# A change to a kernel

A Trainium2 kernel in raw Bass. Each change is traced through the code before it is run; then its result is given, and at the end why.

## The inputs

The reference program's inputs, by name, type and shape:

~~~text
x: float32 [4, 512, 256]
cond_1024: float32 [4, 256]
L0_cond_adaln_mamba_w: float32 [256, 768]
L0_cond_adaln_mamba_b: float32 [768]
L0_cond_adaln_mlp_w: float32 [256, 768]
L0_cond_adaln_mlp_b: float32 [768]
L0_cond_mlp_w1: float32 [256, 512]
L0_cond_mlp_w2: float32 [256, 512]
L0_cond_mlp_w3: float32 [512, 256]
L0_cond_fwd_in_w: float32 [256, 1024]
L0_cond_fwd_xproj_w: float32 [512, 640]
L0_cond_fwd_dt_bias: float32 [512]
L0_cond_fwd_A_log: float32 [512, 64]
L0_cond_fwd_D: float32 [512]
L0_cond_fwd_out_w: float32 [512, 256]
L0_cond_bwd_in_w: float32 [256, 1024]
L0_cond_bwd_xproj_w: float32 [512, 640]
L0_cond_bwd_dt_bias: float32 [512]
L0_cond_bwd_A_log: float32 [512, 64]
L0_cond_bwd_D: float32 [512]
L0_cond_bwd_out_w: float32 [512, 256]
L1_cond_mat_qkv_w: float32 [768, 256]
L1_cond_q_bias: float32 [256]
L1_cond_v_bias: float32 [256]
L1_cond_scale_mul: float32 [1, 16, 1, 1]
L1_cond_proj_w: float32 [256, 256]
L1_cond_proj_b: float32 [256]
L1_cond_ada_w: float32 [1536, 256]
L1_cond_ada_b: float32 [1536]
L1_cond_fc1_w: float32 [1024, 256]
L1_cond_fc1_b: float32 [1024]
L1_cond_fc2_w: float32 [256, 1024]
L1_cond_fc2_b: float32 [256]
~~~

## The kernel

This version passes the check below. Parts that the changes do not touch are left out, as marked.

~~~python
from contextlib import ExitStack
import concourse.bass as bass
from concourse import mybir
F32 = mybir.dt.float32
BF16 = mybir.dt.bfloat16
ALU = mybir.AluOpType
ACT = mybir.ActivationFunctionType
AX = mybir.AxisListType
P = 128
B = 4
L = 512
D = 256
DI = 512
NS = 64
HID = 512
FF = 1024
H = 16
HD = D // H
TT = L // P
KD = D // P
KI = DI // P
KH = HID // P
KF = FF // P
LANE = 32
HG = P // LANE
NG = H // HG
STEPS = TT * NG
UNITS = TT * H
LEAD = 22
S_BANKS = 3
T_BANKS = 3
PAIR = 2
PAIRS = KI // PAIR
ROWS = 4
TURNS = NS // ROWS
HALF = ROWS // 2
SLOTS = 2
CREDIT = SLOTS * PAIRS
WEIGH_CREDIT = HALF * PAIRS + 1
EPS_MAMBA = 1e-5
EPS_LN = 1e-6
EPS_NORM = 1e-12
MAX_SCALE_MUL = 4.605170185988092
SHIFT, SCALE = 0, 1
GATE_MAMBA, GATE_MLP, GAMMA1, GAMMA2 = range(4)
Q_BIAS, V_BIAS, PROJ_B, FC2_B = range(4)
INPUTS = {
# ... lines 48 to 55 left out
    "dt_b": [P, 2, KI],
    "a_log": [P, 2, KI, NS],
    "d_skip": [P, 2, KI],
    "out_w": [P, 2, KI, D],
    "w12": [P, 2, KD, HID],
    "w3": [P, KH, D],
    "qkv_w": [P, KD, 3 * D],
    "row_b": [4, D],
    "scale_mul": [1, H],
    "proj_w": [P, NG, D],
    "fc1_w": [P, KD, FF],
    "fc1_b": [P, KF],
    "fc2_w": [P, KF, D],
}
def build(nc, inp, out):
    ctx = ExitStack()
    with ctx:
        def sb(name, shape, dtype=F32):
            return ctx.enter_context(nc.sbuf_tensor(name, shape, dtype))
        def sem(name):
            return ctx.enter_context(nc.semaphore(name))
        ident = sb("ident", [P, P])
# ... lines 78 to 81 left out
        gate = sb("gate", [P, B, 4, D])
# ... lines 83 to 92 left out
        d_skip = sb("d_skip", [P, 2, KI])
        d_diag = sb("d_diag", [P, 2, KI, P])
        out_w = sb("out_w", [P, 2, KI, D])
        w3 = sb("w3", [P, KH, D])
        qkv_w = sb("qkv_w", [P, KD, 3 * D])
        row_b = sb("row_b", [P, 4, D])
        scale_mul = sb("scale_mul", [P, H])
        scale_cap = sb("scale_cap", [P, H])
        q_scale = sb("q_scale", [P, H])
        proj_w = sb("proj_w", [P, NG, D])
        fc1_b = sb("fc1_b", [P, KF])
        fc2_w = sb("fc2_w", [P, KF, D])
        x_in = sb("x_in", [P, TT, D])
        x_ssm = sb("x_ssm", [P, TT, D])
        x_mlp = sb("x_mlp", [P, TT, D])
        x_att = x_ssm
        x_out = x_mlp
        stats = sb("stats", [P, TT, 6])
        mean_var = sb("mean_var", [P, TT, 2])
# ... lines 112 to 115 left out
        h_t = sb("h_t", [P, KD, L])
# ... lines 117 to 127 left out
        c_spill = nc.dram_tensor("c_spill", [2 * B, TURNS, 2, HALF * L], F32).ap()
        state = states[:, 0:KI, :]
        log_part = state
        y_tok = y_gated[:, :, :, :].rearrange("p a k l -> p a (k l)").rearrange("p a (t c) -> p a t c", c=DI)
        y_chan = states[:, :, :].rearrange("p (a k) l -> p a k l", a=2)
        inflow_tok = [x[:].rearrange("p k l -> p (k l)").rearrange("p (t c) -> p t c", c=DI) for x in (xs, dtx)]
        mod_w = y_gated[:, :, :, :].rearrange("p a k l -> p (a k l)").rearrange("p (k i w d) -> p k i w d", k=KD, i=4, w=2)
        gate_w = log_part[:, :, :].rearrange("p k l -> p (k l)").rearrange("p (k g d) -> p k g d", k=KD, g=4)
        gate_b = c_rows[:, 0, :, :].rearrange("p a (g d) -> p (a g) d", d=D)
        b_tok = sb("b_tok", [P, TT, NS])
        gated = x_norm
        head_sum = sb("head_sum", [P, P])
        qk = xs[:, :, :]
        qk_sq = state[:, :, :]
        v_ones = silu_z[:].rearrange("p k (h e) -> p k h e", e=LANE)
        qk_pad = scan_in[:, :, :].rearrange("p r l -> p (r l)").rearrange("p (t g c) -> p t g c", t=TT, g=2 * NG)
        norm_sq = sb("norm_sq", [P, TT, 2 * H])
        norm = sb("norm", [P, TT, 2 * H])
        norm_max = sb("norm_max", [P, TT, 2 * H])
        norm_inv = sb("norm_inv", [P, TT, 2 * H])
        q_t = dt[:, :, :]
        k_t = dtx[:, :, :]
        probs_t = [y_gated[:, i // KI, i % KI, :] for i in range(2 * KI)] + [states[:, KI + i, :] for i in range(KI)]
        o_lanes = dtx_tok
        sum_inv = h_t
        biased = dt[:, 0:2, :].rearrange("p r l -> p (r l)").rearrange("p (t d) -> p t d", d=D)
        silu_a = log_part[:, :, :]
        ab = xs[:, :, :]
        gelu_h = y_gated[:, :, :, :].rearrange("p a k l -> p (a k) l")
        turned_pairs = [ctx.enter_context(nc.psum_tensor(f"turned{h}", [P, PAIR, L], F32)) for h in range(PAIRS)]
        banks = [turned_pairs[k // PAIR][:, k % PAIR, :] for k in range(KI)]
        banks += [ctx.enter_context(nc.psum_tensor(f"bank{i}", [P, 512], F32))[:] for i in range(KI, 8)]
        first_loaded = sem("first_loaded")
        ssm_loaded = sem("ssm_loaded")
# ... lines 162 to 220 left out
        res_mm = sem("res_mm")
        res_biased = sem("res_biased")
        res_gated = sem("res_gated")
# ... lines 224 to 238 left out
        qk_t_ready = sem("qk_t_ready")
        scores_mm = sem("scores_mm")
        neg_ready = sem("neg_ready")
        q_max_turned = sem("q_max_turned")
        q_max_ready = sem("q_max_ready")
        scores_t_mm = sem("scores_t_mm")
        probs_t_ready = sem("probs_t_ready")
        pv_mm = sem("pv_mm")
        lanes_ready = sem("lanes_ready")
        sums_spread = sem("sums_spread")
        sum_inv_ready = sem("sum_inv_ready")
        o_ready = sem("o_ready")
        pads_zero = sem("pads_zero")
        head_sum_ready = sem("head_sum_ready")
        fc1_mm = sem("fc1_mm")
        fc1_ready = sem("fc1_ready")
        FIRST = ["cond", "mod_w", "mod_b", "gate_w", "gate_b"]
        SSM = ["dt_b", "a_log", "d_skip", "out_w"]
        REST = ["w3", "qkv_w", "row_b", "scale_mul", "proj_w", "fc1_b", "fc2_w"]
        home = dict(cond=cond[:], mod_w=mod_w, mod_b=mod_b[:], gate_w=gate_w, gate_b=gate_b, in_w0=in_w0[:], in_w1=in_w0[:], xproj_w0=xproj_w0[:],
                    xproj_w1=xproj_w0[:],                    dt_b=dt_b[:], a_log=a_log[:], d_skip=d_skip[:], out_w=out_w[:], w12=w12, w3=w3[:], qkv_w=qkv_w[:],
                    row_b=row_b[:], scale_mul=scale_mul[:], proj_w=proj_w[:], fc1_w=fc1_w[:], fc1_b=fc1_b[:], fc2_w=fc2_w[:])
        ROW_INPUTS = ("gate_b", "row_b", "scale_mul")
        def load(eng, name, signal):
            if name[-1] in "01":
                src = inp[name[:-1]][int(name[-1])]
            else:
                src = inp[name].partition_broadcast(P) if name in ROW_INPUTS else inp[name]
            if name == "scale_mul":
                src = inp[name][0, :].partition_broadcast(P)
            eng.dma_start(home[name], src).then_inc(signal, 16)
        def slot_pair(ring, j, h):
            at = (j % SLOTS) * KI + h * PAIR
            return ring[:, at:at + PAIR, :]
        def flat(pair, time):
            return pair.rearrange("p k l -> p (k l)")[:, time]
        RES = 4
# ... lines 276 to 280 left out
        def _(sp):
            sp.sem_inc(out_stored, 16)
            for name in FIRST:
                load(sp, name, first_loaded)
            sp.dma_start(x_in[:], x_rows[0]).then_inc(x_loaded, 16)
            load(sp, "in_w0", in0_loaded)
            load(sp, "xproj_w0", xproj0_loaded)
            for name in SSM:
                load(sp, name, ssm_loaded)
            for name in REST:
                load(sp, name, rest_loaded)
            def spread_rows(n):
                with sp.Fori(0, TURNS) as m:
                    for half in range(2):
                        row = n * NS + m * ROWS + half * HALF
                        sp.wait_ge(weighed, (row - HALF) * PAIRS + WEIGH_CREDIT)
                        sp.dma_start(c_rows[:, half, :, :].rearrange("p j l -> p (j l)"),
                                     c_spill[n, bass.ds(m, 1), half, :].partition_broadcast(P)).then_inc(c_loaded[half], 16)
            def spill(n):
                sp.wait_ge(c_t_ready, n + 1)
                sp.dma_start(c_spill[bass.ds(n, 1)].rearrange("a m h (j l) -> (a m h j) l", l=L), c_t[:]).then_inc(c_spilled, 16)
                sp.wait_ge(c_spilled, (n + 1) * 16)
            def turns(b, last):
                spill(b * 2)
                sp.wait_ge(b_tok_mm, b * 2 + 1)
                load(sp, "in_w1", in0_loaded)
                load(sp, "xproj_w1", xproj0_loaded)
                spread_rows(b * 2)
                spill(b * 2 + 1)
                sp.wait_ge(b_tok_mm, b * 2 + 2)
                load(sp, "w12", w12_loaded)
                sp.dma_start(fc1_w[:], inp["fc1_w"]).then_inc(fc1_loaded, 16)
                spread_rows(b * 2 + 1)
                if not last:
                    sp.wait_ge(res_ready, (b * RES + 1) * 2)
                    sp.dma_start(x_in[:], x_rows[b + 1]).then_inc(x_loaded, 16)
                    sp.wait_ge(mlp_mm, (b + 1) * 2 * KH)
                    load(sp, "xproj_w0", xproj0_loaded)
                    sp.wait_ge(fc1_mm, (b + 1) * KF)
                    load(sp, "in_w0", in0_loaded)
                sp.wait_ge(res_ready, (b * RES + RES) * 2)
                sp.dma_start(out_rows[b], x_out[:]).then_inc(out_stored, 16)
            with sp.Fori(0, B - 1) as b:
                turns(b, False)
            turns(B - 1, True)
            sp.wait_ge(out_stored, 16 * (B + 1))
        @block.gpsimd
        def _(pool):
            pool.memset(ident[:], 0.0).then_inc(ident_zero, 1)
            pool.wait_ge(ident_zero, 1)
            pool.affine_select(out=ident[:], in_=ident[:], compare_op=ALU.not_equal, fill=1.0, base=0,
                               pattern=[[-1, P]], channel_multiplier=1).then_inc(ident_ready, 1)
            pool.wait_ge(ident_ready, 1)
            pool.wait_ge(ssm_loaded, 16 * len(SSM))
            for d in range(2):
                for k in range(KI):
                    pool.tensor_scalar(d_diag[:, d, k, :], ident[:], d_skip[:, d, k:k + 1], None,
                                       ALU.mult).then_inc(diag_ready, 1)
            for i in range(HG):
                lane = i * LANE + HD
                pool.tensor_copy(head_sum[:, i * LANE:(i + 1) * LANE],
                                 ident[:, lane:lane + 1].to_broadcast([P, LANE])).then_inc(head_sum_ready, 1)
            pool.sem_inc(weighed, WEIGH_CREDIT)
            with pool.Fori(0, B) as b:
                for d in range(2):
                    n = b * 2 + d
                    for k in range(KI):
                        pool.wait_ge(dt_ready, n * KI + k + 1)
                        pool.tensor_tensor(dtx[:, k, :], dt[:, k, :], xs[:, k, :], ALU.mult).then_inc(dtx_ready, 1)
                    pool.wait_ge(dtx_ready, (n + 1) * KI)
                    pool.sem_inc(wait_over, 1)
                    with pool.Fori(0, TURNS) as m:
                        for j in range(ROWS):
                            row = n * NS + m * ROWS + j
                            pool.wait_ge(c_loaded[j // HALF], (n * TURNS + m + 1) * 16)
                            c_row = c_rows[:, j // HALF, j % HALF, :].unsqueeze(1).to_broadcast([P, PAIR, L])
                            for h in range(PAIRS):
                                pair = slot_pair(states, j, h)
                                pool.wait_ge(scanned, row * PAIRS + h + 1 + CREDIT)
                                pool.tensor_tensor(pair, pair, c_row, ALU.mult).then_inc(weighed, 1)
                pool.wait_ge(y_ready, (b + 1) * 2 * TT)
                pool.sem_inc(wait_over, 1)
                pool.memset(qk_pad[:], 0.0).then_inc(pads_zero, 1)
                pool.wait_ge(pads_zero, b + 1)
                pool.sem_inc(wait_over, 1)
                key_lanes = qk_pad[:, :, NG:2 * NG, :].rearrange("p t g (h e) -> p t (g h) e", e=LANE)
                pool.memset(key_lanes[:, :, :, HD:HD + 1], -1.0).then_inc(pads_ready, 1)
                pool.memset(v_ones[:], 1.0).then_inc(ones_ready, 1)
                for t in range(TT):
                    pool.wait_ge(qk_ready, b * TT + t + 1)
                    pool.tensor_tensor(qk_sq[:, t, :], qk[:, t, :], qk[:, t, :], ALU.mult).then_inc(sq_ready, 1)
                for g in range(NG - 1):
                    pool.wait_ge(lanes_ready, b * NG + g + 1)
                    pool.wait_ge(sum_inv_ready, b * NG + g + 1)
                    pool.tensor_tensor(o_lanes[:, g, :], o_lanes[:, g, :], sum_inv[:, g % 2, :],
                                       ALU.mult).then_inc(o_ready, 1)
        @block.scalar
        def _(act):
            act.wait_ge(first_loaded, 16 * len(FIRST))
            act.activation(silu_cond[:], cond[:], ACT.Silu).then_inc(cond_ready, 1)
            act.wait_ge(ssm_loaded, 16 * len(SSM))
            act.activation(a_exp[:], a_log[:], ACT.Exp).then_inc(a_exp_done, 1)
            act.wait_ge(cap_ready, 1)
            act.activation(q_scale[:], scale_cap[:], ACT.Exp).then_inc(q_scale_ready, 1)
            def ln(b, i):
                n = b * 4 + i
                act.wait_ge(ln_var, n + 1)
                act.activation(std[:], var_eps[:], ACT.Sqrt).then_inc(ln_std, 1)
                act.wait_ge(ln_turned, n + 1)
                act.activation(h_t[:, 1, :], banks[1], ACT.Identity, bias=mod[:, i, SHIFT, 1, bass.ds(b, 1)],
                               scale=mod[:, i, SCALE, 1, bass.ds(b, 1)]).then_inc(ln_ready, 1)
# ... lines 392 to 396 left out
            with act.Fori(0, B) as b:
                ln(b, 0)
                for d in range(2):
# ... lines 400 to 405 left out
                    for k in range(KI):
                        at = n * KI + k + 1
                        act.wait_ge(dt_relu, at)
                        act.activation(log_part[:, k, :], banks[k], ACT.Abs,
                                       bias=dt_b[:, d, k:k + 1]).then_inc(dt_abs, 1)
                        act.wait_ge(dt_abs, at)
                        act.activation(log_part[:, k, :], log_part[:, k, :], ACT.Exp, scale=-1.0).then_inc(dt_exp, 1)
                        act.wait_ge(dt_exp, at)
                        act.activation(log_part[:, k, :], log_part[:, k, :], ACT.Ln, bias=1.0).then_inc(dt_log, 1)
                    act.wait_ge(b_tok_mm, n + 1)
                    act.activation(b_tok[:].rearrange("p t s -> p (t s)"), banks[KI + 1][:, 0:TT * NS],
                                   ACT.Copy).then_inc(b_tok_ready, 1)
                    for t in range(TT):
                        act.wait_ge(dtx_turned, n * TT + t + 1)
                        act.activation(dtx_tok[:, t, :], banks[t], ACT.Copy).then_inc(dtx_tok_ready, 1)
                    act.wait_ge(b_tok_ready, n + 1)
                    act.wait_ge(dtx_tok_ready, (n + 1) * TT)
# ... lines 423 to 437 left out
                for k in range(KI):
                    act.wait_ge(y_turned, b * 2 * KI + k + 1)
                    act.activation(y_chan[:, 0, k, :], banks[k], ACT.Copy).then_inc(y_chan_act, 1)
                for k in range(KI // 2):
                    act.wait_ge(y_turned, b * 2 * KI + KI + k + 1)
                    act.activation(y_chan[:, 1, k, :], banks[KI + k], ACT.Copy).then_inc(y_chan_act, 1)
                ln(b, 1)
                for m in range(KH):
# ... lines 446 to 450 left out
                for i in range(0, 2 * NG, 2):
                    act.wait_ge(qk_turned, b * 2 * NG + i + 1)
                    to = q_t[:, i, :] if i < NG else k_t[:, i - NG, :]
                    act.activation(to, banks[i], ACT.Copy).then_inc(qk_t_ready, 1)
                def q_max(g):
                    act.wait_ge(q_max_turned, b * NG + g + 1)
                    act.activation(q_t[:, g, :], banks[6], ACT.Copy).then_inc(q_max_ready, 1)
                def lanes(g):
                    act.wait_ge(pv_mm, (b * NG + g + 1) * TT)
                    act.activation(o_lanes[:, g, :], banks[7], ACT.Copy).then_inc(lanes_ready, 1)
                q_max(0)
                for v in range(UNITS):
                    g, at = v // STEPS, v % STEPS
                    act.wait_ge(scores_t_mm, b * UNITS + v + 1)
                    if v >= len(probs_t):
                        act.wait_ge(pv_mm, b * NG * TT + (v - len(probs_t)) // HG + 1)
                    act.activation(probs_t[v % len(probs_t)], banks[S_BANKS + v % T_BANKS], ACT.Exp,
                                   scale=-1.0).then_inc(probs_t_ready, 1)
                    if g and at == HG:
                        lanes(g - 1)
                    if g + 1 < NG and at == STEPS - 3:
                        q_max(g + 1)
                lanes(NG - 1)
                ln(b, 3)
                for m in range(KF):
                    act.wait_ge(fc1_mm, b * KF + m + 1)
                    act.activation(gelu_h[:, m, :], banks[m], ACT.Gelu, bias=fc1_b[:, m:m + 1]).then_inc(fc1_ready, 1)
        @block.tensor
        def _(pe):
            pe.wait_ge(ident_ready, 1)
            pe.wait_ge(first_loaded, 16 * len(FIRST))
            pe.wait_ge(cond_ready, 1)
            pe.sem_inc(inflow_turned, CREDIT)
# ... lines 484 to 498 left out
                        pe.wait_ge(gate_ready, u - 3)
                    for kc in range(KD):
                        last = pe.matmul(banks[1 + u % 4][:, 0:D], c[:, kc, b:b + 1].to_broadcast([P, P]),
                                         gate_w[:, kc, g, :], start=(kc == 0), stop=(kc == KD - 1))
                    last.then_inc(gate_mm, 1)
            pe.wait_ge(gate_ready, 4 * B)
            pe.wait_ge(mod_ready, 2)
            pe.wait_ge(ssm_loaded, 16 * len(SSM))
            pe.wait_ge(diag_ready, 2 * KI)
            pe.wait_ge(head_sum_ready, HG)
            def ln(b, i):
                n = b * 4 + i
                for t in range(TT):
                    pe.wait_ge(ln_norm, n * TT + t + 1)
                    for f in range(KD):
                        last = pe.transpose(banks[f][:, t * P:(t + 1) * P], x_norm[:, t, f * P:(f + 1) * P], ident[:])
                last.then_inc(ln_turned, 1)
                pe.wait_ge(ln_ready, (n + 1) * KD)
            def turn_inflow(n, m, j, h):
                row = n * NS + m * ROWS + j
                pe.wait_ge(inflow_tok_ready, row + 1)
                pe.wait_ge(scanned, (row - 1) * PAIRS + h + 1 + CREDIT)
                for k in range(h * PAIR, (h + 1) * PAIR):
                    for t in range(TT):
                        last = pe.transpose(banks[k][:, t * P:(t + 1) * P], inflow_tok[j % SLOTS][:, t, k * P:(k + 1) * P],
                                            ident[:])
                last.then_inc(inflow_turned, 1)
            def sum_up(n, m, j, h):
                row = n * NS + m * ROWS + j
                pe.wait_ge(weighed, row * PAIRS + h + 1 + WEIGH_CREDIT)
                for k in range(h * PAIR, (h + 1) * PAIR):
                    for t in range(TT):
                        last = pe.matmul(banks[KI + t][:, k * P:(k + 1) * P], states[:, (j % SLOTS) * KI + k, t * P:(t + 1) * P],
                                         ident[:], is_transpose=True, start=False, stop=True, skip_group_check=True)
                last.then_inc(summed, 1)
            def row_step(n, m, j, first=False, last=False):
                if not last:
                    turn_inflow(n, m + (j + 1) // ROWS, (j + 1) % ROWS, 0)
                if not first:
                    sum_up(n, m + (j - 1) // ROWS, (j - 1) % ROWS, 1)
                if not last:
                    turn_inflow(n, m + (j + 1) // ROWS, (j + 1) % ROWS, 1)
                sum_up(n, m, j, 0)
            def residual_rows(lhs, rhs, steps):
                for t in range(TT):
                    for c in range(steps):
                        last = pe.matmul(banks[t // 2][:, (t % 2) * D:(t % 2 + 1) * D], lhs(c, t), rhs(c),
                                         start=(c == 0), stop=(c == steps - 1))
                    if t % 2:
                        last.then_inc(res_mm, 1)
            with pe.Fori(0, B) as b:
                ln(b, 0)
# ... lines 551 to 612 left out
                for d in range(2):
                    for k in range(KI):
# ... lines 615 to 619 left out
                        for t in range(TT):
                            last = pe.matmul(banks[t][:, 0:D], y_chan[:, d, k, t * P:(t + 1) * P], out_w[:, d, k, :],
                                             start=(d == 0 and k == 0), stop=(d == 1 and k == KI - 1))
                            if d == 1 and k == KI - 1 and t % 2:
                                last.then_inc(res_mm, 1)
                ln(b, 1)
                pe.wait_ge(rest_loaded, 16 * len(REST))
# ... lines 627 to 651 left out
                def scores(u):
                    t, g, i = u % STEPS // HG, u // STEPS, u % HG
                    if u >= S_BANKS:
                        pe.wait_ge(neg_ready, b * UNITS + u - S_BANKS + 1)
                    a = slice(i * LANE, (i + 1) * LANE)
                    pe.matmul(banks[u % S_BANKS], q_t[a, g, t * P:(t + 1) * P], k_t[a, g, :], start=True,
                              stop=True).then_inc(scores_mm, 1)
                def turn_q_max(g):
                    pe.wait_ge(neg_ready, b * UNITS + (g + 1) * STEPS)
                    if g >= 2:
                        pe.wait_ge(sum_inv_ready, b * NG + g - 1)
                    for t in range(TT):
                        last = pe.transpose(banks[6][:, t * P:(t + 1) * P], qk_pad[:, t, g, :], ident[:])
                    last.then_inc(q_max_turned, 1)
                def scores_t(v):
                    g, kt, i = v // STEPS, v % STEPS // HG, v % HG
                    if v % STEPS == 0:
                        pe.wait_ge(q_max_ready, b * NG + g + 1)
                    if v >= T_BANKS:
                        pe.wait_ge(probs_t_ready, b * UNITS + v - T_BANKS + 1)
                    a = slice(i * LANE, (i + 1) * LANE)
                    pe.matmul(banks[S_BANKS + v % T_BANKS], k_t[a, g, kt * P:(kt + 1) * P], q_t[a, g, :], start=True,
                              stop=True).then_inc(scores_t_mm, 1)
                def weigh(g, kt):
                    v = g * STEPS + kt * HG
                    pe.wait_ge(probs_t_ready, b * UNITS + v + HG)
                    if g and kt == 0:
                        pe.wait_ge(lanes_ready, b * NG + g)
                    for i in range(HG):
                        last = pe.matmul(banks[7][i * LANE:(i + 1) * LANE, :], v_ones[:, kt, g * HG + i, :],
                                         probs_t[(v + i) % len(probs_t)], start=(kt == 0),
                                         stop=(kt == TT - 1), tile_position=(0, i * LANE))
                    last.then_inc(pv_mm, 1)
                def spread_sums(g):
                    pe.wait_ge(lanes_ready, b * NG + g + 1)
                    pe.matmul(banks[6], head_sum[:], o_lanes[:, g, :], start=True, stop=True).then_inc(sums_spread, 1)
                for u in range(LEAD):
                    scores(u)
                    if u == STEPS + S_BANKS - 1:
                        turn_q_max(0)
                for v in range(UNITS):
                    if v + LEAD < UNITS:
                        scores(v + LEAD)
                    scores_t(v)
                    g, at = v // STEPS, v % STEPS
                    if v >= 2 * HG - 1 and v % HG == HG - 1:
                        weigh((v - HG) // STEPS, (v - HG) % STEPS // HG)
                    if g and at == STEPS // 2:
                        spread_sums(g - 1)
                    if g + 1 < NG and at == STEPS - 3:
                        turn_q_max(g + 1)
                weigh(NG - 1, TT - 1)
                pe.wait_ge(neg_ready, (b + 1) * UNITS)
                for g in range(NG):
                    if g == NG - 1:
                        spread_sums(g)
                    pe.wait_ge(o_ready, b * NG + g + 1)
                    for t in range(TT):
                        last = pe.matmul(banks[t][:, 0:D], o_lanes[:, g, t * P:(t + 1) * P], proj_w[:, g, :],
                                         start=(g == 0), stop=(g == NG - 1))
                        if g == NG - 1 and t % 2:
                            last.then_inc(res_mm, 1)
                ln(b, 3)
                pe.wait_ge(fc1_loaded, 16 * (b + 1))
                for m in range(KF):
                    for kc in range(KD):
                        last = pe.matmul(banks[m], fc1_w[:, kc, m * P:(m + 1) * P], h_t[:, kc, :],
                                         start=(kc == 0), stop=(kc == KD - 1))
                    last.then_inc(fc1_mm, 1)
                pe.wait_ge(fc1_ready, (b + 1) * KF)
                residual_rows(lambda c, t: gelu_h[:, c, t * P:(t + 1) * P], lambda c: fc2_w[:, c, :], KF)
        @block.vector
        def _(dve):
            dve.wait_ge(first_loaded, 16 * len(FIRST))
            dve.wait_ge(mod_mm, 1)
            dve.tensor_tensor(mod[:].rearrange("p i w f b -> p (i w f) b"),
                              banks[0][:, 0:16 * B].rearrange("p (g b) -> p g b", b=B),
                              mod_b[:].rearrange("p i w f -> p (i w f)").unsqueeze(2).to_broadcast([P, 16, B]),
                              ALU.add).then_inc(mod_sum, 1)
            dve.wait_ge(mod_sum, 1)
            one_plus = mod[:, :, SCALE, :, :].rearrange("p i f b -> p i (f b)")
            dve.tensor_scalar(one_plus, one_plus, 1.0, None, ALU.add).then_inc(mod_ready, 2)
            for b in range(B):
                for g in range(4):
                    u = b * 4 + g
                    dve.wait_ge(gate_mm, u + 1)
                    dve.tensor_tensor(gate[:, b, g, :], banks[1 + u % 4][:, 0:D], gate_b[:, g, :],
                                      ALU.add).then_inc(gate_ready, 1)
            dve.wait_ge(a_exp_done, 1)
            dve.tensor_scalar(a_neg[:], a_exp[:], -1.0, None, ALU.mult).then_inc(a_ready, 1)
            dve.wait_ge(rest_loaded, 16 * len(REST))
            dve.tensor_scalar(scale_cap[:], scale_mul[:], MAX_SCALE_MUL, None, ALU.min).then_inc(cap_ready, 1)
# ... lines 744 to 747 left out
            def ln(b, i, x, eps):
                n = b * 4 + i
                for t in range(TT if i == 0 else 0):
                    dve.bn_stats(stats[:, t, :], x[:, t, :]).then_inc(ln_stat, 1)
                dve.wait_ge(ln_stat, (n + 1) * TT)
                dve.sem_inc(wait_over, 1)
                for t in range(TT):
                    dve.bn_aggr(mean_var[:, t, :], stats[:, t, :]).then_inc(ln_aggr, 1)
                dve.wait_ge(ln_aggr, (n + 1) * TT)
                dve.tensor_scalar(var_eps[:], mean_var[:, :, 1], eps, None, ALU.add).then_inc(ln_var, 1)
                dve.wait_ge(ln_std, n + 1)
                dve.reciprocal(rstd[:], std[:]).then_inc(ln_rstd, 1)
                dve.wait_ge(ln_rstd, n + 1)
                for t in range(TT):
                    dve.tensor_scalar(x_norm[:, t, :], x[:, t, :], mean_var[:, t, 0:1], rstd[:, t:t + 1],
                                      ALU.subtract, ALU.mult).then_inc(ln_norm, 1)
                dve.wait_ge(ln_turned, n + 1)
                dve.tensor_scalar(h_t[:, 0, :], banks[0], mod[:, i, SCALE, 0, bass.ds(b, 1)], mod[:, i, SHIFT, 0, bass.ds(b, 1)],
                                  ALU.mult, ALU.add).then_inc(ln_ready, 1)
            def add_up(b, i, n, tiles):
                dve.wait_ge(res_gated, n + 1)
                dve.tensor_tensor(x_of[i + 1][:, tiles, :], x_of[i][:, tiles, :], gated[:, tiles, :],
                                  ALU.add).then_inc(res_ready, 1)
                if i + 1 < RES:
                    dve.wait_ge(res_ready, n + 1)
                    for t in range(tiles.start, tiles.stop):
                        dve.bn_stats(stats[:, t, :], x_of[i + 1][:, t, :]).then_inc(ln_stat, 1)
            def residual(b, i, g, bias=None):
                for p in range(2):
                    n = (b * RES + i) * 2 + p
                    tiles = slice(2 * p, 2 * p + 2)
                    dve.wait_ge(res_mm, n + 1)
                    if i == 0:
                        for t in range(2 * p, 2 * p + 2):
                            last = dve.tensor_tensor(gated[:, t, :], banks[t][:, 0:D], gate[:, b, g, :], ALU.mult)
                        last.then_inc(res_gated, 1)
                        add_up(b, i, n, tiles)
                        continue
                    if i == 2:
                        for t in range(2 * p, 2 * p + 2):
                            last = dve.tensor_tensor(biased[:, t, :], banks[t][:, 0:D], row_b[:, bias, :], ALU.add)
                        last.then_inc(res_biased, 1)
                        dve.wait_ge(res_biased, b * 4 + p + 1)
                        dve.tensor_tensor(gated[:, tiles, :], biased[:, tiles, :],
                                          gate[:, b, g, :].unsqueeze(1).to_broadcast([P, 2, D]), ALU.mult).then_inc(res_gated, 1)
                        add_up(b, i, n, tiles)
                        continue
                    src = banks[p].rearrange("p (t d) -> p t d", d=D)
                    if bias is not None:
                        dve.tensor_tensor(biased[:, tiles, :], src, row_b[:, bias:bias + 1, :].to_broadcast([P, 2, D]),
                                          ALU.add).then_inc(res_biased, 1)
                        dve.wait_ge(res_biased, b * 4 + (2 if i == 3 else 0) + p + 1)
                        src = biased[:, tiles, :]
                    dve.tensor_tensor(gated[:, tiles, :], src, gate[:, b, g, :].unsqueeze(1).to_broadcast([P, 2, D]),
                                      ALU.mult).then_inc(res_gated, 1)
                    add_up(b, i, n, tiles)
            def add_log(n, k):
                dve.wait_ge(dt_relu, n * KI + k + 1)
                dve.wait_ge(dt_log, n * KI + k + 1)
                dve.tensor_tensor(dt[:, k, :], dt[:, k, :], log_part[:, k, :], ALU.add).then_inc(dt_ready, 1)
            with dve.Fori(0, B) as b:
                dve.wait_ge(x_loaded, (b + 1) * 16)
                ln(b, 0, x_in, EPS_MAMBA)
                for d in range(2):
# ... lines 812 to 817 left out
                    for k in range(KI):
                        dve.wait_ge(xproj_mm, at + k + 1)
                        dve.tensor_scalar(dt[:, k, :], banks[k], dt_b[:, d, k:k + 1], 0.0,
                                          ALU.add, ALU.max).then_inc(dt_relu, 1)
                        if k:
                            add_log(n, k - 1)
# ... lines 824 to 828 left out
                    with dve.Fori(0, TURNS) as m:
                        for j in range(ROWS):
                            row = n * NS + m * ROWS + j
                            for h in range(PAIRS):
# ... lines 833 to 835 left out
                                dve.tensor_tensor_scan(flat(slot_pair(states, j, h), time), flat(slot_pair(decay, j, h), time),
                                                       flat(turned_pairs[h][:], time), 0.0, ALU.mult, ALU.add).then_inc(scanned, 1)
                    dve.wait_ge(summed, (n + 1) * NS * PAIRS + CREDIT)
                    for t in range(TT):
                        dve.tensor_tensor(y_tok[:, d, t, :], banks[KI + t], silu_z[:, t, :], ALU.mult).then_inc(y_ready, 1)
                for k in range(KI // 2, KI):
                    dve.wait_ge(y_turned, b * 2 * KI + KI + k + 1)
# ... lines 843 to 846 left out
                for m in range(KH):
                    dve.wait_ge(mlp_silu, b * KH + m + 1)
                    dve.wait_ge(mlp_mm, (b * KH + m + 1) * 2)
                    dve.tensor_tensor(ab[:, m, :], banks[4 + m], silu_a[:, m, :], ALU.mult).then_inc(mlp_ready, 1)
                residual(b, 1, GATE_MLP)
                ln(b, 2, x_mlp, EPS_LN)
                dve.wait_ge(ones_ready, b + 1)
                def sum_squares(t):
                    dve.wait_ge(sq_ready, b * TT + t + 1)
                    dve.tensor_reduce(norm_sq[:, t, :], qk_sq[:, t, :].rearrange("p (h e) -> p h e", e=HD), AX.X,
                                      ALU.add).then_inc(norm_sq_ready, 1)
                for t in range(TT):
                    dve.wait_ge(qkv_mm, b * TT + t + 1)
                    dve.tensor_tensor(qk[:, t, 0:D], banks[t][:, 0:D], row_b[:, Q_BIAS, :], ALU.add)
                    dve.tensor_copy(qk[:, t, D:2 * D], banks[t][:, D:2 * D]).then_inc(qk_ready, 1)
                    dve.tensor_tensor(v_ones[:, t, :, 0:HD], banks[4 + t][:, 0:D].rearrange("p (h e) -> p h e", e=HD),
                                      row_b[:, V_BIAS, :].rearrange("p (h e) -> p h e", e=HD),
                                      ALU.add).then_inc(v_ready, 1)
                    if t:
                        sum_squares(t - 1)
# ... lines 867 to 869 left out
                dve.wait_ge(norm_max_ready, b + 1)
                dve.reciprocal(norm_inv[:], norm_max[:]).then_inc(norm_inv_ready, 1)
                dve.wait_ge(norm_inv_ready, b + 1)
                dve.tensor_tensor(norm_inv[:, :, 0:H], norm_inv[:, :, 0:H],
                                  q_scale[:].unsqueeze(1).to_broadcast([P, TT, H]), ALU.mult).then_inc(q_inv_ready, 1)
                dve.tensor_scalar(norm_inv[:, :, H:2 * H], norm_inv[:, :, H:2 * H], -1.0, None,
                                  ALU.mult).then_inc(q_inv_ready, 1)
                dve.wait_ge(q_inv_ready, (b + 1) * 2)
                dve.wait_ge(pads_ready, b + 1)
                for t in range(TT):
                    pad = qk_pad[:, t, :, :].rearrange("p g (h e) -> p (g h) e", e=LANE)
                    dve.tensor_tensor(pad[:, :, 0:HD], qk[:, t, :].rearrange("p (h e) -> p h e", e=HD),
                                      norm_inv[:, t, :].unsqueeze(2).to_broadcast([P, 2 * H, HD]),
                                      ALU.mult).then_inc(qk_unit, 1)
                for i in range(1, 2 * NG, 2):
                    dve.wait_ge(qk_turned, b * 2 * NG + i + 1)
                    to = q_t[:, i, :] if i < NG else k_t[:, i - NG, :]
                    dve.tensor_copy(to, banks[i]).then_inc(qk_t_ready, 1)
                def least(u):
                    t, g, i = u % STEPS // HG, u // STEPS, u % HG
                    dve.wait_ge(scores_mm, b * UNITS + u + 1)
                    lane = i * LANE + HD
                    dve.tensor_reduce(qk_pad[:, t, g, lane:lane + 1], banks[u % S_BANKS], AX.X,
                                      ALU.min).then_inc(neg_ready, 1)
                def invert(g):
                    dve.wait_ge(sums_spread, b * NG + g + 1)
                    if g >= 2:
                        dve.wait_ge(o_ready, b * NG + g - 1)
                    dve.reciprocal(sum_inv[:, g % 2, :], banks[6]).then_inc(sum_inv_ready, 1)
                for u in range(UNITS):
                    least(u)
                    if u >= LEAD and (u - LEAD) // STEPS and (u - LEAD) % STEPS == STEPS // 2:
                        invert((u - LEAD) // STEPS - 1)
                for g in range(2, NG):
                    invert(g)
                dve.wait_ge(lanes_ready, (b + 1) * NG)
                dve.wait_ge(sum_inv_ready, (b + 1) * NG)
                dve.tensor_tensor(o_lanes[:, NG - 1, :], o_lanes[:, NG - 1, :], sum_inv[:, (NG - 1) % 2, :],
                                  ALU.mult).then_inc(o_ready, 1)
                residual(b, 2, GAMMA1, PROJ_B)
                ln(b, 3, x_att, EPS_LN)
                residual(b, 3, GAMMA2, FC2_B)
def kernel(**inputs):
    import numpy as np
    import concourse.bacc as bacc
    from concourse.bass_utils import run_bass_kernel_spmd
    a = {k: np.asarray(v) for k, v in inputs.items()}
    def cut(w):
        return w.reshape(-1, P, *w.shape[1:]).swapaxes(0, 1)
    def in_lanes(w):
        padded = np.zeros((NG, HG, LANE, D), np.float32)
        padded[:, :, 0:HD, :] = w.reshape(NG, HG, HD, D)
        return padded.reshape(NG, P, D).swapaxes(0, 1)
    mamba_w, mlp_w, ada_w = a["L0_cond_adaln_mamba_w"], a["L0_cond_adaln_mlp_w"], a["L1_cond_ada_w"].T
    mamba_b, mlp_b, ada_b = a["L0_cond_adaln_mamba_b"], a["L0_cond_adaln_mlp_b"], a["L1_cond_ada_b"]
    def col(w, i):
        return w[..., i * D:(i + 1) * D]
    pairs_w = [(col(mamba_w, 0), col(mamba_w, 1)), (col(mlp_w, 0), col(mlp_w, 1)),
               (col(ada_w, 4), col(ada_w, 2)), (col(ada_w, 5), col(ada_w, 3))]
    pairs_b = [(col(mamba_b, 0), col(mamba_b, 1)), (col(mlp_b, 0), col(mlp_b, 1)),
               (col(ada_b, 4), col(ada_b, 2)), (col(ada_b, 5), col(ada_b, 3))]
    gates_w = [col(mamba_w, 2), col(mlp_w, 2), col(ada_w, 0), col(ada_w, 1)]
    gates_b = [col(mamba_b, 2), col(mlp_b, 2), col(ada_b, 0), col(ada_b, 1)]
    def both(name):
        return np.stack([cut(a[f"L0_cond_{d}_{name}"]) for d in ("fwd", "bwd")], 1)
    laid = {
# ... lines 936 to 943 left out
        "dt_b": both("dt_bias"),
        "a_log": both("A_log"),
        "d_skip": both("D"),
        "out_w": both("out_w"),
        "w12": np.stack([cut(a["L0_cond_mlp_w1"]), cut(a["L0_cond_mlp_w2"])], 1),
        "w3": cut(a["L0_cond_mlp_w3"]),
        "qkv_w": cut(a["L1_cond_mat_qkv_w"].T),
        "row_b": np.stack([a[f"L1_cond_{v}"] for v in ("q_bias", "v_bias", "proj_b", "fc2_b")], 0),
        "scale_mul": a["L1_cond_scale_mul"].reshape(1, H),
        "proj_w": in_lanes(a["L1_cond_proj_w"].T),
        "fc1_w": cut(a["L1_cond_fc1_w"].T),
        "fc1_b": cut(a["L1_cond_fc1_b"]),
        "fc2_w": cut(a["L1_cond_fc2_w"].T),
    }
    nc = bacc.Bacc("TRN2", target_bir_lowering=False, num_devices=1)
    arrays, aps = {}, {}
    for name, shape in INPUTS.items():
        arrays[f"in_{name}"] = np.ascontiguousarray(laid[name]).reshape(shape)
        aps[name] = nc.dram_tensor(f"in_{name}", shape, F32, kind="ExternalInput").ap()
    out = nc.dram_tensor("out", [B, L, D], F32, kind="ExternalOutput").ap()
# ... lines 964 to 967 left out
~~~

## The check

Each version is built for the chip and then run in the instruction-level simulator with its race detector on. The run must end, and the outputs must be finite and agree with the reference within bounds. A version can fail by a data race, a semaphore race, a deadlock, NaN or inf, wrong values, a read of memory that it has not written, or a refusal by the build. The simulator fills memory that was never written with NaN and refuses most reads of bytes that still belong to an earlier tile.

## Change 1, to the kernel above

~~~diff
--- before.py
+++ after.py
@@ -62,7 +62,7 @@
     "qkv_w": [P, KD, 3 * D],
     "row_b": [4, D],
     "scale_mul": [1, H],
-    "proj_w": [P, NG, D],
+    "proj_w": [P, KD, D],
     "fc1_w": [P, KD, FF],
     "fc1_b": [P, KF],
     "fc2_w": [P, KF, D],
@@ -99,7 +99,7 @@
         scale_mul = sb("scale_mul", [P, H])
         scale_cap = sb("scale_cap", [P, H])
         q_scale = sb("q_scale", [P, H])
-        proj_w = sb("proj_w", [P, NG, D])
+        proj_w = sb("proj_w", [P, KD, D])
         fc1_b = sb("fc1_b", [P, KF])
         fc2_w = sb("fc2_w", [P, KF, D])
         x_in = sb("x_in", [P, TT, D])
@@ -136,7 +136,6 @@
         gate_b = c_rows[:, 0, :, :].rearrange("p a (g d) -> p (a g) d", d=D)
         b_tok = sb("b_tok", [P, TT, NS])
         gated = x_norm
-        head_sum = sb("head_sum", [P, P])
         qk = xs[:, :, :]
         qk_sq = state[:, :, :]
         v_ones = silu_z[:].rearrange("p k (h e) -> p k h e", e=LANE)
@@ -149,7 +148,9 @@
         k_t = dtx[:, :, :]
         probs_t = [y_gated[:, i // KI, i % KI, :] for i in range(2 * KI)] + [states[:, KI + i, :] for i in range(KI)]
         o_lanes = dtx_tok
-        sum_inv = h_t
+        sum_inv = sb("sum_inv", [P, 2, TT, HG])
+        o_rows = state[:, 0:2, :].rearrange("p r l -> p (r l)").rearrange("p (t d) -> p t d", d=D)
+        o_t = state[:, 2:2 + KD, :]
         biased = dt[:, 0:2, :].rearrange("p r l -> p (r l)").rearrange("p (t d) -> p t d", d=D)
         silu_a = log_part[:, :, :]
         ab = xs[:, :, :]
@@ -245,11 +246,12 @@
         probs_t_ready = sem("probs_t_ready")
         pv_mm = sem("pv_mm")
         lanes_ready = sem("lanes_ready")
-        sums_spread = sem("sums_spread")
+        lanes_turned = sem("lanes_turned")
         sum_inv_ready = sem("sum_inv_ready")
         o_ready = sem("o_ready")
+        o_turned = sem("o_turned")
+        o_t_ready = sem("o_t_ready")
         pads_zero = sem("pads_zero")
-        head_sum_ready = sem("head_sum_ready")
         fc1_mm = sem("fc1_mm")
         fc1_ready = sem("fc1_ready")
         FIRST = ["cond", "mod_w", "mod_b", "gate_w", "gate_b"]
@@ -336,10 +338,6 @@
                 for k in range(KI):
                     pool.tensor_scalar(d_diag[:, d, k, :], ident[:], d_skip[:, d, k:k + 1], None,
                                        ALU.mult).then_inc(diag_ready, 1)
-            for i in range(HG):
-                lane = i * LANE + HD
-                pool.tensor_copy(head_sum[:, i * LANE:(i + 1) * LANE],
-                                 ident[:, lane:lane + 1].to_broadcast([P, LANE])).then_inc(head_sum_ready, 1)
             pool.sem_inc(weighed, WEIGH_CREDIT)
             with pool.Fori(0, B) as b:
                 for d in range(2):
@@ -369,11 +367,6 @@
                 for t in range(TT):
                     pool.wait_ge(qk_ready, b * TT + t + 1)
                     pool.tensor_tensor(qk_sq[:, t, :], qk[:, t, :], qk[:, t, :], ALU.mult).then_inc(sq_ready, 1)
-                for g in range(NG - 1):
-                    pool.wait_ge(lanes_ready, b * NG + g + 1)
-                    pool.wait_ge(sum_inv_ready, b * NG + g + 1)
-                    pool.tensor_tensor(o_lanes[:, g, :], o_lanes[:, g, :], sum_inv[:, g % 2, :],
-                                       ALU.mult).then_inc(o_ready, 1)
         @block.scalar
         def _(act):
             act.wait_ge(first_loaded, 16 * len(FIRST))
@@ -471,6 +464,8 @@
                     if g + 1 < NG and at == STEPS - 3:
                         q_max(g + 1)
                 lanes(NG - 1)
+                act.wait_ge(o_turned, b + 1)
+                act.activation(o_t[:, 1, :], banks[1], ACT.Copy).then_inc(o_t_ready, 1)
                 ln(b, 3)
                 for m in range(KF):
                     act.wait_ge(fc1_mm, b * KF + m + 1)
@@ -505,7 +500,6 @@
             pe.wait_ge(mod_ready, 2)
             pe.wait_ge(ssm_loaded, 16 * len(SSM))
             pe.wait_ge(diag_ready, 2 * KI)
-            pe.wait_ge(head_sum_ready, HG)
             def ln(b, i):
                 n = b * 4 + i
                 for t in range(TT):
@@ -659,7 +653,7 @@
                 def turn_q_max(g):
                     pe.wait_ge(neg_ready, b * UNITS + (g + 1) * STEPS)
                     if g >= 2:
-                        pe.wait_ge(sum_inv_ready, b * NG + g - 1)
+                        pe.wait_ge(o_ready, b * NG + g - 1)
                     for t in range(TT):
                         last = pe.transpose(banks[6][:, t * P:(t + 1) * P], qk_pad[:, t, g, :], ident[:])
                     last.then_inc(q_max_turned, 1)
@@ -682,9 +676,13 @@
                                          probs_t[(v + i) % len(probs_t)], start=(kt == 0),
                                          stop=(kt == TT - 1), tile_position=(0, i * LANE))
                     last.then_inc(pv_mm, 1)
-                def spread_sums(g):
+                def turn_lanes(g):
                     pe.wait_ge(lanes_ready, b * NG + g + 1)
-                    pe.matmul(banks[6], head_sum[:], o_lanes[:, g, :], start=True, stop=True).then_inc(sums_spread, 1)
+                    if g == NG - 1:
+                        pe.wait_ge(o_ready, b * NG + g)
+                    for t in range(TT):
+                        last = pe.transpose(banks[6][:, t * P:(t + 1) * P], o_lanes[:, g, t * P:(t + 1) * P], ident[:])
+                    last.then_inc(lanes_turned, 1)
                 for u in range(LEAD):
                     scores(u)
                     if u == STEPS + S_BANKS - 1:
@@ -697,20 +695,18 @@
                     if v >= 2 * HG - 1 and v % HG == HG - 1:
                         weigh((v - HG) // STEPS, (v - HG) % STEPS // HG)
                     if g and at == STEPS // 2:
-                        spread_sums(g - 1)
+                        turn_lanes(g - 1)
                     if g + 1 < NG and at == STEPS - 3:
                         turn_q_max(g + 1)
                 weigh(NG - 1, TT - 1)
-                pe.wait_ge(neg_ready, (b + 1) * UNITS)
-                for g in range(NG):
-                    if g == NG - 1:
-                        spread_sums(g)
-                    pe.wait_ge(o_ready, b * NG + g + 1)
-                    for t in range(TT):
-                        last = pe.matmul(banks[t][:, 0:D], o_lanes[:, g, t * P:(t + 1) * P], proj_w[:, g, :],
-                                         start=(g == 0), stop=(g == NG - 1))
-                        if g == NG - 1 and t % 2:
-                            last.then_inc(res_mm, 1)
+                turn_lanes(NG - 1)
+                pe.wait_ge(o_ready, (b + 1) * NG)
+                for t in range(TT):
+                    for f in range(KD):
+                        last = pe.transpose(banks[f][:, t * P:(t + 1) * P], o_rows[:, t, f * P:(f + 1) * P], ident[:])
+                last.then_inc(o_turned, 1)
+                pe.wait_ge(o_t_ready, (b + 1) * KD)
+                residual_rows(lambda c, t: o_t[:, c, t * P:(t + 1) * P], lambda c: proj_w[:, c, :], KD)
                 ln(b, 3)
                 pe.wait_ge(fc1_loaded, 16 * (b + 1))
                 for m in range(KF):
@@ -783,15 +779,6 @@
                         last.then_inc(res_gated, 1)
                         add_up(b, i, n, tiles)
                         continue
-                    if i == 2:
-                        for t in range(2 * p, 2 * p + 2):
-                            last = dve.tensor_tensor(biased[:, t, :], banks[t][:, 0:D], row_b[:, bias, :], ALU.add)
-                        last.then_inc(res_biased, 1)
-                        dve.wait_ge(res_biased, b * 4 + p + 1)
-                        dve.tensor_tensor(gated[:, tiles, :], biased[:, tiles, :],
-                                          gate[:, b, g, :].unsqueeze(1).to_broadcast([P, 2, D]), ALU.mult).then_inc(res_gated, 1)
-                        add_up(b, i, n, tiles)
-                        continue
                     src = banks[p].rearrange("p (t d) -> p t d", d=D)
                     if bias is not None:
                         dve.tensor_tensor(biased[:, tiles, :], src, row_b[:, bias:bias + 1, :].to_broadcast([P, 2, D]),
@@ -891,21 +878,22 @@
                     lane = i * LANE + HD
                     dve.tensor_reduce(qk_pad[:, t, g, lane:lane + 1], banks[u % S_BANKS], AX.X,
                                       ALU.min).then_inc(neg_ready, 1)
-                def invert(g):
-                    dve.wait_ge(sums_spread, b * NG + g + 1)
-                    if g >= 2:
-                        dve.wait_ge(o_ready, b * NG + g - 1)
-                    dve.reciprocal(sum_inv[:, g % 2, :], banks[6]).then_inc(sum_inv_ready, 1)
+                def divide(g):
+                    o = banks[6].rearrange("p (t i e) -> p t i e", t=TT, e=LANE)
+                    dve.wait_ge(lanes_turned, b * NG + g + 1)
+                    dve.reciprocal(sum_inv[:, g % 2, :, :], o[:, :, :, HD]).then_inc(sum_inv_ready, 1)
+                    dve.wait_ge(sum_inv_ready, b * NG + g + 1)
+                    dve.tensor_tensor(o_rows[:, :, g * HG * HD:(g + 1) * HG * HD].rearrange("p t (i e) -> p t i e", e=HD),
+                                      o[:, :, :, 0:HD], sum_inv[:, g % 2, :, :].unsqueeze(3).to_broadcast([P, TT, HG, HD]),
+                                      ALU.mult).then_inc(o_ready, 1)
                 for u in range(UNITS):
                     least(u)
                     if u >= LEAD and (u - LEAD) // STEPS and (u - LEAD) % STEPS == STEPS // 2:
-                        invert((u - LEAD) // STEPS - 1)
+                        divide((u - LEAD) // STEPS - 1)
                 for g in range(2, NG):
-                    invert(g)
-                dve.wait_ge(lanes_ready, (b + 1) * NG)
-                dve.wait_ge(sum_inv_ready, (b + 1) * NG)
-                dve.tensor_tensor(o_lanes[:, NG - 1, :], o_lanes[:, NG - 1, :], sum_inv[:, (NG - 1) % 2, :],
-                                  ALU.mult).then_inc(o_ready, 1)
+                    divide(g)
+                dve.wait_ge(o_turned, b + 1)
+                dve.tensor_copy(o_t[:, 0, :], banks[0]).then_inc(o_t_ready, 1)
                 residual(b, 2, GAMMA1, PROJ_B)
                 ln(b, 3, x_att, EPS_LN)
                 residual(b, 3, GAMMA2, FC2_B)
@@ -916,10 +904,6 @@
     a = {k: np.asarray(v) for k, v in inputs.items()}
     def cut(w):
         return w.reshape(-1, P, *w.shape[1:]).swapaxes(0, 1)
-    def in_lanes(w):
-        padded = np.zeros((NG, HG, LANE, D), np.float32)
-        padded[:, :, 0:HD, :] = w.reshape(NG, HG, HD, D)
-        return padded.reshape(NG, P, D).swapaxes(0, 1)
     mamba_w, mlp_w, ada_w = a["L0_cond_adaln_mamba_w"], a["L0_cond_adaln_mlp_w"], a["L1_cond_ada_w"].T
     mamba_b, mlp_b, ada_b = a["L0_cond_adaln_mamba_b"], a["L0_cond_adaln_mlp_b"], a["L1_cond_ada_b"]
     def col(w, i):
@@ -950,7 +934,7 @@
         "qkv_w": cut(a["L1_cond_mat_qkv_w"].T),
         "row_b": np.stack([a[f"L1_cond_{v}"] for v in ("q_bias", "v_bias", "proj_b", "fc2_b")], 0),
         "scale_mul": a["L1_cond_scale_mul"].reshape(1, H),
-        "proj_w": in_lanes(a["L1_cond_proj_w"].T),
+        "proj_w": cut(a["L1_cond_proj_w"].T),
         "fc1_w": cut(a["L1_cond_fc1_w"].T),
         "fc1_b": cut(a["L1_cond_fc1_b"]),
         "fc2_w": cut(a["L1_cond_fc2_w"].T),
~~~

### Trace

1. The diff, hunk by hunk.
   - Input and SBUF `proj_w`: `[P, NG, D]` becomes `[P, KD, D]`.
   - `head_sum` is removed.
   - `sum_inv` leaves `h_t` for its own `[P, 2, TT, HG]`. `o_rows` is `state[:, 0:2]`, `o_t` is `state[:, 2:4]`.
   - Semaphores `sums_spread` and `head_sum_ready` go; `lanes_turned`, `o_turned` and `o_t_ready` come.
   - Pool: the `head_sum` copies and the in-place scaling of `o_lanes` go.
   - ACT: waits `o_turned`, copies bank 1 to `o_t[:, 1]`.
   - PE: the `head_sum_ready` wait goes; `turn_q_max` waits on `o_ready`; `spread_sums` becomes `turn_lanes`; the `neg_ready` wait before the projection goes; transposes of `o_rows` into banks 0 and 1, then `residual_rows`.
   - DVE: the `i == 2` branch goes, `invert` becomes `divide`, and bank 0 is copied to `o_t[:, 0]`.
   - Host: `in_lanes` becomes `cut`.

2. Sizes. HG = 4, NG = 4, HD = 16, TT = 4, KD = 2, STEPS = 16, UNITS = 64, LEAD = 22. `sum_inv` adds 2·4·4·4 = 128 bytes per partition. `head_sum` frees 512 and `proj_w` frees 2048. SBUF use falls. One semaphore more, against the 256 on the core, of which some are reserved.

3. Layout. `weigh` puts head i of group g on partitions i·32 to i·32+31 of bank 7: e = 0..15 are values, e = 16..31 sums, from the ones that `v_ones` keeps. All 128 rows are written before `lanes` copies them. The transpose of tokens t·128.. puts tokens on partitions and i·32+e on columns t·128.. of bank 6. `o[:, :, :, HD]` is `[P, 4, 4]`, the sums. The product goes to feature g·64 + i·16 + e = head·16 + e. `cut` of the 256-row weight gives row c·128+p at `[p, c]`; `o_t[p, c, token]` is the same feature. The contraction agrees.

4. Operand legality. The multiply has one PSUM input `[P,4,4,16]` (steps 128, 32, 1) and one SBUF input broadcast over e, output steps 256, 16, 1. Three free dimensions fit the three 3-D patterns that the Trainium skill's scalar-operands page names for this instruction. Only one tensor input is in PSUM, as the PSUM page demands. The transposes write fp32 into one bank each.

5. Bank 6, suspicion: can a writer overtake a reader? In order on PE: `turn_q_max(0)` after u = 18; `turn_q_max(1)` at v = 13; `turn_lanes(0)` at v = 24; `turn_q_max(2)` at 29; `turn_lanes(1)` at 40; `turn_q_max(3)` at 45; `turn_lanes(2)` at 56; `turn_lanes(3)` after the loop.
   - Before v = 13, 24, 40 and 56, `scores_t(0)`, `(16)`, `(32)`, `(48)` waited for `q_max_ready`, so the ACT reads are over.
   - `turn_q_max(2)` waits `o_ready` 1 and `turn_q_max(3)` waits 2: `divide(0)` and `divide(1)` are done.
   - `turn_lanes(3)` waits `o_ready` b·4+3: `divide(2)` is done.
   `o_ready` sits on the multiply, the second read; the reciprocal before it was waited for through `sum_inv_ready`. Each handover has its line. fc1 writes bank 6 only after `pe.wait_ge(o_ready, (b + 1) * NG)`.

6. Deadlock. DVE calls `divide(0)` after `least(46)`, since (46-22)%16 = 8. PE issues `scores(46)` at v = 24, which needs `least(43)`, then `turn_lanes(0)`, which needs `lanes(0)`. ACT does that after v = 20, with `weigh(0,3)` issued at v = 19. No part needs `least(47)`. At v = 29, `neg_ready` 48 needs `least(47)`, which follows `divide(0)`. `divide(1)` follows `least(62)`; `scores(62)` and `turn_lanes(1)` are both at v = 40. At v = 45, 64 minima are wanted and `scores(63)` went out at v = 41. The tail: `lanes(3)` needs `weigh(3,3)`, issued before `turn_lanes(3)`; `divide(2)` needs the turn at v = 56. Then `divide(3)`, `o_turned`, both copies, `o_t_ready` 2. No cycle.

7. The removed `pe.wait_ge(neg_ready, (b + 1) * UNITS)`: do transposes into banks 0 and 1 meet running minima? `turn_q_max(3)` waits for `b * UNITS + (3 + 1) * STEPS`, the same 64, and PE passed it at v = 45. Bank 2 is covered likewise. Closed.

8. `sum_inv` slots. `divide(2)` rewrites slot 0, last read by `divide(0)`'s multiply. PE waited `o_ready` 1 at v = 29 before issuing `turn_lanes(2)`, whose `lanes_turned` DVE awaits. `divide(3)` rewrites slot 1; `turn_lanes(3)` waited `o_ready` 3. The read after write is held by `dve.wait_ge(sum_inv_ready, ...)`. The next batch lies behind PE's wait for all four.

9. `o_rows` and `o_t` in `states[:, 0:4]`. During attention `probs_t` takes `y_gated` and `states[:, 4:8]`, so slots 0 to 3 are not in it. `qk_sq` lived there: Pool's writes are awaited by `sq_ready`, and the DVE reductions feed `norm_inv` and hence every score; the waits between `norm_sq` and `norm_max` are partly in omitted lines, but `norm_max_ready` depends on those data. `silu_a` and `y_chan` were read before ln 2. `o_rows` is read by PE after `o_ready` 4(b+1); each column range is written once. The next `log_part` write by ACT follows the next batch's `dt_relu`, far behind PE's reads of `o_t`.

10. Banks 0 and 1. PE transposes, increments `o_turned`; DVE reads bank 0 and ACT bank 1, different banks. PE waits `o_t_ready` 2(b+1), which needs both increments. `residual_rows` then writes tiles 0 and 1 into bank 0, tiles 2 and 3 into bank 1, one complete group after another, so `start` clearing a bank's bits costs a finished group nothing. `res_mm` rises twice, at t = 1 and t = 3.

11. DVE `residual(b, 2, ...)` now takes the general branch: `banks[p]` as two 256-column tiles, matching step 10. `res_biased` waits b·4+p+1, that is 1 and 2, and i = 3 continues with 3 and 4; i = 1 has no bias. `biased` over `q_t` is written after `res_mm`, when PE's score reads are over.

12. Removed Pool work. Pool now goes early to the next batch and stops at `dt_ready` of that batch, which DVE increments after this batch's end, so `dtx` (`k_t`) is not overwritten while scores read it. `o_lanes` is written only by ACT and read by PE; ACT's next write follows `o_turned`. No printed line still uses `head_sum` or `sums_spread`. `ident` is waited for at PE's start.

13. Weighing. No fault is found. The riskiest new access is the pair of DVE reads of bank 6 in `divide(2)` against `turn_lanes(3)`, closed by `pe.wait_ge(o_ready, b * NG + g)`; next is the reuse of banks 0 and 1, closed by `turn_q_max(3)`'s wait. The remaining doubt is in the omitted lines. The forecast is a pass.

Verdict before the run: it passes the check (chance of passing: 93 in 100).

### Result

The version passed the check. It also gave the right result on a Trainium2 chip.

## Why change 1 passed

A near version failed with a data race:

~~~text
PsumBankConflict: PSUM bank conflict (core 0): PE WRITE(bank6) and the earlier DVE READ(bank6) both use PSUM bank 6, partitions 0-31, and nothing orders them: the earlier instruction is DVE instruction #463 and engine PE is only synchronized with DVE instructions through #461.
Prior Instruction I-5172 : DVE TensorTensor wait:S[sum_inv_ready]>=R[DVE_tmp_4784] out=[dt.float32@states_set+128:[[4096, 128], [256, 4], [1, 64]]] in=[dt.float32@bank6_set:[[512, 128], [32, 16], [1, 16]], dt.float32@sum_inv_set:[[32, 128], [1, 16], [0, 16]]] op=AluOpType.mult  update:S[o_ready]++1
[cut]
~~~

From that version to this one:

~~~diff
--- before.py
+++ after.py
@@ -679,4 +679,6 @@
                 def turn_lanes(g):
                     pe.wait_ge(lanes_ready, b * NG + g + 1)
+                    if g == NG - 1:
+                        pe.wait_ge(o_ready, b * NG + g)
                     for t in range(TT):
                         last = pe.transpose(banks[6][:, t * P:(t + 1) * P], o_lanes[:, g, t * P:(t + 1) * P], ident[:])
~~~

The place most likely to break was bank 6 between `divide(2)` and `turn_lanes(3)`. `divide` reads the bank twice, and only its multiply increments `o_ready`.

Earlier handovers are covered by `turn_q_max`. Its wait `pe.wait_ge(o_ready, b * NG + g - 1)` demands 1 at g = 2 and 2 at g = 3, ahead of `turn_lanes(1)` and `turn_lanes(2)`. No `turn_q_max(4)` exists, and `lanes_ready` reports an ACT copy of bank 7, not a DVE read of bank 6. The added wait asks for b·4+3, reached when the multiply of `divide(2)` is complete.

The near version lacks that wait. Its message names a PE write of bank 6 against DVE instruction #463, a TensorTensor. The output offset 128 = 2·64 identifies g = 2, so the write is likely a transpose of `turn_lanes(3)`.

The old kernel issued `spread_sums(3)` only after waiting for `o_ready` b·4+3, and Pool gave that increment after `sum_inv_ready`.

The deciding rule is in the message and the PSUM page: two engines' accesses to one bank and quadrant need an order. The page says such an overlap on trn2 raises an error and mostly gives the reader wrong data. The near version on a chip: not run.

The trace in hindsight. The forecast was right. Step 5 decided it: it listed the PE writes of bank 6 during attention, and the later ones of fc1, and found that `turn_lanes(3)` waits for `o_ready` b·4+3, placed on the second DVE read. Step 13 named that same pair as the riskiest. Step 9 rested in part on omitted lines for the path from `norm_sq` to `norm_max`; the pass turned up no fault there. The passes in the simulator and on the chip also fit step 3's layout and step 6's finding of no cycle.

To carry over. When a PSUM bank's reader gains a second read and its handover semaphore is changed, list each later writer of that bank, the last one after the loop included, and find for each a wait that the final read satisfies.
